# A change to a kernel

A Trainium2 kernel in raw Bass. Each change is traced through the code before it is run; then its result is given, and at the end why.

## The inputs

From the reference program:

~~~python
kernel_name = 'mk_perceiver_d1_seqx_r4_c2b384'
~~~

The reference program's inputs, by name, type and shape:

~~~text
x: float32 [32, 32, 256]
ctx_1024: float32 [32, 257, 256]
L0_xattn_Wq: float32 [256, 256]
L0_xattn_bq: float32 [256]
L0_xattn_Wk: float32 [256, 256]
L0_xattn_bk: float32 [256]
L0_xattn_Wv: float32 [256, 256]
L0_xattn_bv: float32 [256]
L0_attn_Wq: float32 [256, 1024]
L0_attn_Wk: float32 [256, 1024]
L0_attn_Wv: float32 [256, 1024]
L0_attn_Wo: float32 [1024, 256]
L0_attn_W_feat: float32 [64, 128]
L0_ffn_w1: float32 [1024, 256]
L0_ffn_w2: float32 [256, 1024]
~~~

## The kernel

This version passes the check below. Parts that the changes do not touch are left out, as marked.

~~~python
from contextlib import ExitStack
import concourse.bass as bass
import numpy as np
from concourse import mybir
F32 = mybir.dt.float32
F32R = mybir.dt.float32r
BF16 = mybir.dt.bfloat16
ALU = mybir.AluOpType
ACT = mybir.ActivationFunctionType
AX = mybir.AxisListType
P = 128
B, T, D = 32, 32, 256
L = 257
NG = B * T // P
BG = P // T
PT = 2 * T
DC = D // P
H, HD, NF = 16, 64, 128
E = H * HD
HALF_E = E // 2
PAIRS = H // 2
STEPS = 2 * PAIRS
HALF = NG // 2
TOK = HALF * P
VW = HD + 1
HID = 4 * D
HC = HID // P
LN_EPS, DEN_EPS, Q_EPS = 1e-5, 1e-6, 1e-5
ROUND = 12582912.0
CB = 3
LAST = NG - 1
def build(nc, x, ctx, ctxT, xWq, bq, xWk, bk, xWvT, bv, aWq, aWk, aWv, aWo, Wf, w1T, w2T,
          ident_d, mask_d, seq_d, out):
    with ExitStack() as stack:
        def sem(name):
            return stack.enter_context(nc.semaphore(name))
        def bank(name, shape, dt=F32):
            return stack.enter_context(nc.psum_tensor(name, shape, dt))
        base = (nc.sbuf_base + 63) // 64 * 64
        size = {F32: 4, F32R: 4, BF16: 2}
        class Region:
            def __init__(self, at):
                self.at = at
            def take(self, name, shape, dt=F32):
                t = nc.alloc_sbuf_tensor_at(name, shape, dt, offset=self.at)
                self.at += (int(np.prod(shape[1:])) * size[dt] + 31) // 32 * 32
                return t
        keep = Region(base)
        res = keep.take("res", [P, NG, D])
        nT_hi = keep.take("nT_hi", [P, DC, NG * P], F32R)
        nT_lo = keep.take("nT_lo", [P, DC, NG * P], F32R)
        wp_raw = keep.take("wp_raw", [P, 2, DC, P])
        w1q = keep.take("w1q", [P, DC, HID], BF16)
        w2q = keep.take("w2q", [P, HC, D], BF16)
        ident = keep.take("ident", [P, P])
        identb = keep.take("identb", [P, P], BF16)
        mask = keep.take("mask", [P, PT])
        feat = keep.take("feat", [P, NF])
        feat_hi = keep.take("feat_hi", [P, NF], F32R)
# ... lines 60 to 71 left out
        qsc = keep.take("qsc", [P, 8, NG])
        den = keep.take("den", [P, 2, 2 * HALF])
        rden = keep.take("rden", [P, 2, 2 * HALF])
        bqk = keep.take("bqk", [P, 4, DC])
        spare = keep.take("spare", [P, 2])
        v_aug = Region(keep.at)
        keep_v = v_aug
        va = keep_v.take("va", [P, NG, H, VW])
        z = Region(keep_v.at)
        phi = [[[z.take(f"phi{h}{t}{hd}", [P, TOK]) for hd in range(2)] for t in range(2)] for h in range(2)]
        wv_hi = keep_v.take("wv_hi", [P, DC, E], F32R)
        wv_lo = keep_v.take("wv_lo", [P, DC, E], F32R)
        ctx_at = keep_v.at
        z = Region(ctx_at)
        cT = [z.take(f"cT{i}", [P, DC, BG, L]) for i in range(CB)]
        cn = [z.take(f"cn{i}", [P, BG, 2, D]) for i in range(CB)]
        end_ctx = z.at
        z = Region(ctx_at)
        y = z.take("y", [P, NG, E])
        wo = z.take("wo", [P, HC, D])
        wo_hi = z.take("wo_hi", [P, HC, D], F32R)
        work_at = max(end_ctx, z.at)
        z2 = Region(work_at)
        x_hi = [[z2.take(f"x_hi{h}{t}", [P, TOK], F32R) for t in range(2)] for h in range(2)]
        x_lo = [[z2.take(f"x_lo{h}{t}", [P, TOK], F32R) for t in range(2)] for h in range(2)]
        sq_hi = [[z2.take(f"sq_hi{h}{t}", [P, TOK], F32R) for t in range(2)] for h in range(2)]
        sq_lo = [[z2.take(f"sq_lo{h}{t}", [P, TOK], F32R) for t in range(2)] for h in range(2)]
        sq = [[z2.take(f"sq{h}{t}", [P, TOK]) for t in range(2)] for h in range(2)]
        w1_raw = z2.take("w1_raw", [P, DC, HID])
        w2_raw = z2.take("w2_raw", [P, HC, D])
        smk = [z2.take(f"smk{h}", [P, 2 * HALF, PT]) for h in range(2)]
        z = Region(work_at)
        wv_raw = z.take("wv_raw", [P, DC, E])
        xwq = z.take("xwq", [P, DC, D])
        xwk = z.take("xwk", [P, DC, D])
        xwv = z.take("xwv", [P, DC, D])
        bvb = z.take("bvb", [P, D])
        m_hi = z.take("m_hi", [P, DC, D], F32R)
        m_lo = z.take("m_lo", [P, DC, D], F32R)
        v1b = z.take("v1b", [P, D + 2])
        xn = z.take("xn", [P, HALF, D])
        xT_hi = z.take("xT_hi", [P, DC, TOK], F32R)
        xT_lo = z.take("xT_lo", [P, DC, TOK], F32R)
        qkT = [z.take(f"qkT{i}", [P, DC, TOK]) for i in range(2)]
        prob = [z.take(f"prob{i}", [P, L + 3]) for i in range(2)]
        pT = z.take("pT", [P, 2, P])
        cl = z.take("cl", [P, NG, D])
        z.at = max(z.at, z2.at - 2 * size[F32] * 2 * HALF * PT)
        xn2 = [z.take(f"xn2_{i}", [P, D]) for i in range(2)]
        z.at = max(z.at, z2.at)
        xwv_hi = z.take("xwv_hi", [P, DC, D], F32R)
        xwv_lo = z.take("xwv_lo", [P, DC, D], F32R)
        av = z.take("av", [P, D])
        avT_hi = z.take("avT_hi", [P, DC, P], F32R)
        avT_lo = z.take("avT_lo", [P, DC, P], F32R)
        wo_lo = Region(z2.at).take("wo_lo", [P, HC, D], F32R)
        z3 = Region(work_at)
        yT_hi = [z3.take(f"yT_hi{i}", [P, HC, P], F32R) for i in range(2)]
        yT_lo = [z3.take(f"yT_lo{i}", [P, HC, P], F32R) for i in range(2)]
        xn3 = z3.take("xn3", [P, D])
        xr3 = z3.take("xr3", [P, D])
        aq = z3.take("aq", [P, D], BF16)
        aqT = z3.take("aqT", [P, DC, P], BF16)
        hid = [z3.take(f"hid{i}", [P, HID]) for i in range(2)]
        hr = z3.take("hr", [P, HID])
        hq = z3.take("hq", [P, HID], BF16)
        hqT = z3.take("hqT", [P, HC, P], BF16)
        hr_last = z3.take("hr_last", [P, HID])
        hqT_last = z3.take("hqT_last", [P, HC, P], BF16)
        fin = [z3.take(f"fin{i}", [P, D]) for i in range(2)]
        top = max(z.at, z2.at, z3.at)
        assert top <= nc.sbuf_usable_end, (top, nc.sbuf_usable_end)
        b0, b1, b2, b3 = (bank(f"b{i}", [P, 512]) for i in range(4))
        b45 = bank("b45", [P, 2, 512])
        b67 = bank("b67", [P, 2, 512])
        b4, b5, b6, b7 = b45[:, 0, :], b45[:, 1, :], b67[:, 0, :], b67[:, 1, :]
        def load_last(eng, b, g0, g1):
            eng.dma_start(cl[T * b:T * (b + 1), g0:g1, :], ctx[:, 2 * P, :].rearrange(
                "(g b) d -> b g d", b=BG)[b:b + 1, g0:g1].broadcast_to([T, g1 - g0, D])
                ).then_inc(ld_cl[(g0 + 1) // 2], 16)
        def qk_bank(j, m):
            return (b7, b6)[m][:, 0:D] if j < 2 else b7[:, m * D:(m + 1) * D]
        def out_bank(g):
            return b2[:, 0:D] if g == LAST - 1 else b7[:, 0:D]
        def proj_bank(s, t):
            return ((b5, b7), (b4, b6))[s][t] if s < 2 else (b0, b1)[t][:]
        ld_x = [sem(f"ld_x{i}") for i in range(3)]
        ld_cl = [sem(f"ld_cl{i}") for i in range(3)]
        ld_m, ld_bq, ld_bk, ld_ident, ld_bv = (sem(n) for n in ("ld_m", "ld_bq", "ld_bk", "ld_ident", "ld_bv"))
        ld_c, ld_wv, ld_xwv, ld_w1, ld_w2, ld_qk, ld_wo = (
            sem(n) for n in ("ld_consts", "ld_wv", "ld_xwv", "ld_w1", "ld_w2",
                             "ld_qk", "ld_wo"))
        ld_cT = [sem(f"ld_cT{i}") for i in range(CB)]
# ... lines 165 to 171 left out
        wv_h, wv_l = sem("wv_h"), sem("wv_l")
        split1, w_sum, w_bc, w_scale, w_half, w_low, w_quant = (
            sem(n) for n in ("split1", "w_sum", "w_bc", "w_scale", "w_half", "w_low", "w_quant"))
        ln_var = [sem(f"ln_var{i}") for i in range(3)]
        ln_rstd = [sem(f"ln_rstd{i}") for i in range(3)]
        ln_out = [sem(f"ln_out{i}") for i in range(3)]
        t_sum = sem("t_sum")
        xT_mm, xT_h, xT_l = sem("xT_mm"), sem("xT_h"), sem("xT_l")
        qk_mm, qk_cp = sem("qk_mm"), sem("qk_cp")
        sc_mm, sc_bias, sc_exp = sem("sc_mm"), sem("sc_bias"), sem("sc_exp")
        pT_mm, pT_cp = sem("pT_mm"), sem("pT_cp")
        av_mm, av_cp, avT_mm, avT_h, avT_l = (sem(n) for n in ("av_mm", "av_cp", "avT_mm", "avT_h", "avT_l"))
        wv_mm, x1_cp = sem("wv_mm"), sem("x1_cp")
        nT_mm, nT_h, nT_l = sem("nT_mm"), sem("nT_h"), sem("nT_l")
        v_mm, v_cp = sem("v_mm"), sem("v_cp")
        w_split, wo_split = sem("w_split"), sem("wo_split")
        a_mm = sem("a_mm")
        x_h, x_l = sem("x_h"), sem("x_l")
        sq_f, sq_h, sq_l = sem("sq_f"), sem("sq_h"), sem("sq_l")
        f_mm, f_exp = sem("f_mm"), sem("f_exp")
        s_mm, s_mask = sem("s_mm"), sem("s_mask")
        n_mm, n_den, n_rden, n_y = (sem(n) for n in ("n_mm", "n_den", "n_rden", "n_y"))
        out_scale = [sem(f"out_scale{i}") for i in range(2)]
        yT_mm, yT_a, yT_d, o_mm, x2_cp = (sem(n) for n in ("yT_mm", "yT_a", "yT_d", "o_mm", "x2_cp"))
        a_scale, ar_r, aq_r, aqT_mm, aqT_cp = (sem(n) for n in ("a_scale", "ar_r", "aq_r", "aqT_mm", "aqT_cp"))
        h_mm, h_act, h_scale, hr_r, hq_r, hqT_mm, hqT_cp, f2_mm, fin_r = (
            sem(n) for n in ("h_mm", "h_act", "h_scale", "hr_r", "hq_r", "hqT_mm", "hqT_cp", "f2_mm", "fin_r"))
        hr_d, hT_mm, hT_a, hT_d = (sem(n) for n in ("hr_d", "hT_mm", "hT_a", "hT_d"))
        block = stack.enter_context(nc.Block())
        @block.sync
        def _(sp):
            def load_cT(g):
                if g >= CB:
                    sp.wait_ge(sc_mm, g - CB + 1)
                sp.dma_start(cT[g % CB][:], ctxT[:, BG * g:BG * (g + 1), :].rearrange(
                    "(c p) b k -> p c b k", p=P)).then_inc(ld_cT[g % CB], 16)
            def load_cn(g):
                if g >= CB:
                    sp.wait_ge(av_mm, g - CB + 1)
                sp.dma_start(cn[g % CB][:], ctx[BG * g:BG * (g + 1), 0:2 * P, :].rearrange(
                    "b (p c) d -> p b c d", c=2)).then_inc(ld_cn[g % CB], 16)
            def load_pair(p):
                for t, w in enumerate((aWq, aWk)):
                    sp.dma_start(wp_raw[:, t], w.rearrange("(c p) n -> p c n", p=P)[:, :, p * P:(p + 1) * P]
                                 ).then_inc(ld_qk, 16)
            def load_x(n, g0, g1):
                sp.dma_start(res[:, g0:g1, :], x.rearrange("(g p) d -> p g d", p=P)[:, g0:g1, :]).then_inc(ld_x[n], 16)
            load_x(0, 0, 2)
            sp.dma_start(xwk[:], xWk.rearrange("(c p) d -> p c d", p=P)).then_inc(ld_m, 16)
            load_x(1, 2, 4)
            load_cT(0)
            load_cn(0)
            sp.dma_start(cT[1][:], ctxT[:, BG:2 * BG, :].rearrange("(c p) b k -> p c b k", p=P)).then_inc(ld_cT[1], 16)
            load_x(2, 4, NG)
            sp.dma_start(cn[1][:], ctx[BG:2 * BG, 0:2 * P, :].rearrange("b (p c) d -> p b c d", c=2)
                         ).then_inc(ld_cn[1], 16)
            sp.dma_start(cT[2][:], ctxT[:, 2 * BG:3 * BG, :].rearrange("(c p) b k -> p c b k", p=P)
                         ).then_inc(ld_cT[2], 16)
            sp.dma_start(cn[2][:], ctx[2 * BG:3 * BG, 0:2 * P, :].rearrange("b (p c) d -> p b c d", c=2)
                         ).then_inc(ld_cn[2], 16)
            for b in range(BG):
                load_last(sp, b, 2, 4)
            load_cT(3)
            sp.dma_start(wv_raw[:], aWv.rearrange("(c p) n -> p c n", p=P)).then_inc(ld_wv, 16)
            load_cn(3)
            load_cT(4)
            for b in range(BG):
                load_last(sp, b, 4, NG)
            load_cn(4)
            for g in range(5, NG):
                if g == NG - 2:
                    load_pair(0)
                    sp.dma_start(mask[:], mask_d).then_inc(ld_c, 16)
                    sp.dma_start(feat[0:HD, :], Wf).then_inc(ld_c, 16)
                    sp.dma_start(feat[HD:P, :], Wf).then_inc(ld_c, 16)
                load_cT(g)
                load_cn(g)
            sp.wait_ge(av_cp, NG)
            sp.dma_start(w1_raw[:], w1T.rearrange("(c p) n -> p c n", p=P)).then_inc(ld_w1, 16)
            sp.dma_start(w2_raw[:], w2T.rearrange("(c p) n -> p c n", p=P)).then_inc(ld_w2, 16)
            sp.dma_start(wo[:], aWo.rearrange("(c p) n -> p c n", p=P)).then_inc(ld_wo, 16)
            for p in range(1, PAIRS):
                sp.wait_ge(w_split, p * 4)
                load_pair(p)
            outv = out.rearrange("(g p) d -> g p d", p=P)
            for g in range(NG):
                sp.wait_ge(fin_r, g + 1)
                sp.dma_start(outv[g], fin[g % 2][:]).then_inc(stored[g % 2], 16)
            for s in stored:
                sp.wait_ge(s, 16 * NG // 2)
        @block.gpsimd
        def _(pool):
            nc.gpsimd.memset(ones[:], 1.0).then_inc(setup_pool, 1)
            nc.gpsimd.memset(va[:, :, :, HD:VW], 1.0).then_inc(setup_pool, 1)
            def x_rstd(j):
                pool.wait_ge(ln_var[0], j + 1)
                nc.gpsimd.tensor_tensor(lnr[:, 0, 2 * j:2 * j + 2], lnv[:, 0, 2 * j:2 * j + 2],
                                        mh[:, 0:2], ALU.pow).then_inc(ln_rstd[0], 1)
            def add_bias(g):
                pool.wait_ge(ln_out[0], g + 1)
                if g == 0:
                    pool.wait_ge(ld_bv, 16)
                nc.gpsimd.tensor_tensor(res[:, g, :], res[:, g, :], bvb[:], ALU.add).then_inc(res_b, 1)
            def rstd(n, g):
                pool.wait_ge(ln_var[n], g + 1)
                nc.gpsimd.tensor_tensor(lnr[:, n, g:g + 1], lnv[:, n, g:g + 1], mh[:, 0:1],
                                        ALU.pow).then_inc(ln_rstd[n], 1)
            pool.wait_ge(setup_dve, 1)
            x_rstd(0)
            x_rstd(1)
            pool.wait_ge(ln_out[0], 4)
            pool.wait_ge(ld_xwv, 16)
            nc.gpsimd.tensor_copy(xwv_hi[:], xwv[:]).then_inc(split1, 1)
            pool.wait_ge(split1, 1)
            for c in range(DC):
                nc.gpsimd.tensor_tensor(xwv_lo[:, c], xwv[:, c], xwv_hi[:, c].bitcast(F32),
# ... lines 288 to 291 left out
            def split_pair(p, waits):
                pool.wait_ge(ld_qk, p * 32 + 32)
                for t in range(2):
                    if waits is not None:
                        pool.wait_ge(a_mm, waits + t)
                    nc.gpsimd.tensor_copy(wp_hi[:, t], wp_raw[:, t]).then_inc(w_split, 1)
                    pool.wait_ge(w_split, p * 4 + 2 * t + 1)
                    nc.gpsimd.tensor_tensor(wp_lo[:, t], wp_raw[:, t], wp_hi[:, t].bitcast(F32),
                                            ALU.subtract).then_inc(w_split, 1)
            for g in range(NG):
# ... lines 302 to 304 left out
                if g < 4:
                    pool.wait_ge(ln_out[1], g + 1)
                if g == 0:
                    add_bias(3)
# ... lines 309 to 313 left out
            def squares_low(s):
                for t in range(2):
                    pool.wait_ge(sq_f, 2 * s + t + 1)
                    pool.wait_ge(sq_h, 2 * s + t + 1)
                    if s >= 2:
                        pool.wait_ge(f_mm, 4 * (s - 2) + 2 * t + 2)
                    nc.gpsimd.tensor_tensor(sq_lo[s % 2][t][:], sq[s % 2][t][:], sq_hi[s % 2][t][:].bitcast(F32),
                                            ALU.subtract).then_inc(sq_l, 1)
            def quantise_w(k):
                n, at = k // 4, slice(512 * (k % 4), 512 * (k % 4 + 1))
                raw = (w1_raw, w2_raw)[n][:].rearrange("p c n -> p (c n)")[:, at]
                dst = (w1q, w2q)[n][:].rearrange("p c n -> p (c n)")[:, at]
                if k == 0:
                    pool.wait_ge(w_half, 2)
                nc.gpsimd.tensor_scalar(dst, raw, wsum[:, 6 + n:7 + n], None, ALU.is_lt).then_inc(w_low, 1)
                pool.wait_ge(w_low, 2 * k + 1)
                nc.gpsimd.tensor_scalar(raw, raw, wsum[:, 4 + n:5 + n], None, ALU.is_gt).then_inc(w_low, 1)
                pool.wait_ge(w_low, 2 * k + 2)
                nc.gpsimd.tensor_tensor(dst, raw, dst, ALU.subtract).then_inc(w_quant, 1)
            def split_wo(k):
                if k == 0:
                    pool.wait_ge(ld_wo, 16)
                at = slice(2 * k, 2 * k + 2)
                nc.gpsimd.tensor_copy(wo_hi[:, at], wo[:, at]).then_inc(wo_split, 1)
                pool.wait_ge(wo_split, 2 * k + 1)
                nc.gpsimd.tensor_tensor(wo_lo[:, at], wo[:, at], wo_hi[:, at].bitcast(F32),
                                        ALU.subtract).then_inc(wo_split, 1)
            for s in range(STEPS):
                if s % 2 == 1 and s // 2 + 1 < PAIRS:
                    split_pair(s // 2 + 1, 2 * s + 1)
                squares_low(s)
                if s in (2, 4, 6, 8):
                    split_wo(s // 2 - 1)
                if s % 2 == 0 and s >= 4:
                    quantise_w(s // 2 - 2)
            quantise_w(6)
            quantise_w(7)
            def round_a(g):
                pool.wait_ge(a_scale, g + 1)
                if g >= 1:
                    pool.wait_ge(aq_r, g)
                nc.gpsimd.tensor_scalar(xr3[:], xn3[:], qsc[:, 2, g:g + 1], ROUND, ALU.mult, ALU.add).then_inc(ar_r, 1)
            def round_h(g):
                pool.wait_ge(h_scale, g + 1)
                if g >= 1:
                    pool.wait_ge(hq_r, g)
                nc.gpsimd.tensor_scalar(hr[:], hid[g % 2][:], qsc[:, 6, g:g + 1], ROUND, ALU.mult,
                                        ALU.add).then_inc(hr_r, 1)
            def output_scale(k, n, g, ready):
                pool.wait_ge(ready, g + 1)
                nc.gpsimd.tensor_tensor(qsc[:, k + 3, g:g + 1], qsc[:, k + 1, g:g + 1], wsum[:, 2 + n:3 + n],
                                        ALU.mult).then_inc(out_scale[n], 1)
            for i in range(NG + 1):
                if i < NG:
# ... lines 368 to 376 left out
        def _(act):
            def copy(dst, src):
                return nc.scalar.activation(dst, src, ACT.Copy)
            def xT(j):
                act.wait_ge(xT_mm, j + 1)
                if j >= 2:
                    act.wait_ge(qk_mm, 2 * j - 2)
                copy(xT_hi[:, :, (j % 2) * 2 * P:(j % 2 + 1) * 2 * P], b5.rearrange("p (c n) -> p c n", c=DC)
                     ).then_inc(xT_h, 1)
            def qk(j):
                at = (j % 2) * 2 * P
                for m in range(DC):
                    act.wait_ge(qk_mm, 2 * j + m + 1 if j < 2 else 2 * j + 2)
                    if j == 0 and m == 0:
                        act.wait_ge(u_cp, 1)
                    nc.scalar.activation(qkT[j // 2][:, m, at:at + 2 * P], qk_bank(j, m), ACT.Identity,
                                         bias=bqk[:, 2, m:m + 1]).then_inc(qk_cp, 1)
            def exp(g):
                act.wait_ge(sc_bias, g + 1)
                if g >= 2:
                    act.wait_ge(pT_mm, g - 1)
                    act.wait_ge(av_cp, g - 1)
                nc.scalar.activation(prob[g % 2][:, 0:L], b1[:, 0:L], ACT.Exp, bias=sm[:, 2, g:g + 1],
                                     accum_out=sm[:, 3, g:g + 1]).then_inc(sc_exp, 1)
            def pTc(g):
                act.wait_ge(pT_mm, g + 1)
                if g >= 1:
                    act.wait_ge(av_mm, g)
                copy(pT[:], b3[:, 0:2 * P]).then_inc(pT_cp, 1)
            def avT(g):
                act.wait_ge(avT_mm, g + 1)
                if g >= 1:
                    act.wait_ge(wv_mm, g)
                copy(avT_hi[:], b4[:, D:2 * D]).then_inc(avT_h, 1)
            def nT(g):
                act.wait_ge(nT_mm, g + 1)
                copy(nT_hi[:, :, g * P:(g + 1) * P], b3[:, D:2 * D]).then_inc(nT_h, 1)
            def vcopy(g, hh):
                act.wait_ge(v_mm, 2 * g + hh + 1)
                if g == 0:
                    act.wait_ge(setup_pool, 2)
                copy(va[:, g, hh * 8:hh * 8 + 8, 0:HD], (b2[:], b6)[hh].rearrange("p (h d) -> p h d", d=HD)
                     ).then_inc(v_cp, 1)
            def weight_sum(n, raw, junk_out, load):
                act.wait_ge(load, 16)
                nc.scalar.activation(junk_out, raw, ACT.Abs, accum_out=wsum[:, n:n + 1]).then_inc(w_sum, 1)
            def squares(s, *ts):
                for t in ts or (0, 1):
                    act.wait_ge(a_mm, s * 2 + 1 + t)
                    if s >= 2:
                        act.wait_ge(sq_l, 2 * (s - 2) + t + 1)
                        act.wait_ge(f_mm, 4 * (s - 2) + 2 * t + 2)
                    nc.scalar.activation(sq[s % 2][t][:], proj_bank(s, t), ACT.Square).then_inc(sq_f, 1)
                    nc.scalar.activation(sq_hi[s % 2][t][:], proj_bank(s, t), ACT.Square).then_inc(sq_h, 1)
            def split_wv(hh):
                if hh == 0:
                    act.wait_ge(ld_wv, 16)
                cols = slice(HALF_E * hh, HALF_E * (hh + 1))
                copy(wv_hi[:, :, cols], wv_raw[:, :, cols]).then_inc(wv_h, 1)
# ... lines 436 to 440 left out
            for b in range(BG):
                load_last(act, b, 0, 2)
            act.dma_start(bvb[:], bv.rearrange("(a d) -> a d", a=1).broadcast_to([P, D])).then_inc(ld_bv, 16)
            act.wait_ge(m_mm, 1)
            copy(m_hi[:], b4.rearrange("p (c d) -> p c d", c=DC)).then_inc(m_h, 1)
# ... lines 446 to 475 left out
            def features(s, *ts):
                if s >= 2:
                    act.wait_ge(s_mm, s - 1)
                for t in ts or (0, 1):
                    for a in range(2):
                        act.wait_ge(f_mm, 4 * s + 2 * t + a + 1)
                        nc.scalar.activation(phi[s % 2][t][a][:], (b2, b3)[a][:], ACT.Exp).then_inc(f_exp, 1)
            for i in range(1, STEPS + 1):
                if i == 1:
                    features(0, 0)
                if i < STEPS:
                    squares(i)
                if i == 1:
# ... lines 489 to 491 left out
                if i == 1:
                    weight_sum(0, w1_raw[:], w1q[:], ld_w1)
                if i == 2:
                    weight_sum(1, w2_raw[:], w2q[:], ld_w2)
            def yTc(g, c):
                if g >= 2:
                    act.wait_ge(o_mm, g - 1)
                act.wait_ge(yT_mm, 2 * g + c + 1)
                copy(yT_hi[g % 2][:, 4 * c:4 * c + 4, :], (b0, b1)[c][:]).then_inc(yT_a, 1)
            def cast_a(g):
                act.wait_ge(ar_r, g + 1)
                if g >= 1:
                    act.wait_ge(aqT_mm, g)
                nc.scalar.activation(aq[:], xr3[:], ACT.Copy, bias=-ROUND).then_inc(aq_r, 1)
            def aqTc(g):
                act.wait_ge(aqT_mm, g + 1)
                if g >= 1:
                    act.wait_ge(h_mm, 2 * g)
                copy(aqT[:], b3[:].bitcast(BF16)[:, 0:D]).then_inc(aqT_cp, 1)
            def gelu(g):
                if g >= 2:
                    act.wait_ge(hr_r, g - 1)
                act.wait_ge(out_scale[0], g + 1)
                for c in range(2):
                    act.wait_ge(h_mm, 2 * g + c + 1)
                    nc.scalar.activation(hid[g % 2][:, 512 * c:512 * c + 512], b45[:, c, :], ACT.Gelu,
                                         scale=qsc[:, 3, g:g + 1]).then_inc(h_act, 1)
            def cast_h(g):
                act.wait_ge(hr_r, g + 1)
                if g >= 1:
                    act.wait_ge(hqT_mm, g)
                nc.scalar.activation(hq[:], hr[:], ACT.Copy, bias=-ROUND).then_inc(hq_r, 1)
            def hqTc(g):
                act.wait_ge(hqT_mm, g + 1)
                if g >= 1:
                    act.wait_ge(f2_mm, g)
                copy(hqT[:], b6.bitcast(BF16)).then_inc(hqT_cp, 1)
            def late_hqTc(g, c):
                act.wait_ge(hT_mm, 2 * (g - LAST + 1) + c + 1)
                if g < LAST:
                    act.wait_ge(f2_mm, g)
                nc.scalar.activation((hqT, hqT_last)[g - LAST + 1][:, 4 * c:4 * c + 4, :],
                                     (b0[:], b1[:], b4)[2 * (g - LAST + 1) + c], ACT.Copy, bias=-ROUND
                                     ).then_inc(hT_a, 1)
            nc.scalar.activation(spare[:], ones[:, 0:2], ACT.Gelu)
            yTc(0, 0)
            yTc(0, 1)
            act.wait_ge(s_mask, STEPS)
            for i in range(NG + 1):
                if i + 1 < NG:
                    yTc(i + 1, 0)
                if 0 <= i - 1 < LAST:
                    cast_a(i - 1)
                    aqTc(i - 1)
                if 0 <= i - 3 < LAST - 1:
                    hqTc(i - 3)
                if i + 1 < NG:
                    yTc(i + 1, 1)
                if 0 <= i - 1 < NG:
                    gelu(i - 1)
                if 0 <= i - 2 < LAST - 1:
                    cast_h(i - 2)
            late_hqTc(LAST - 1, 0)
            late_hqTc(LAST - 1, 1)
            late_hqTc(LAST, 0)
        @block.vector
        def _(dve):
            count = [0]
            def link(ins):
                count[0] += 1
                ins.then_inc(dve_step, 1)
                dve.wait_ge(dve_step, count[0])
            def mark(ins):
                count[0] += 1
                ins.then_inc(dve_step, 1)
            def settle():
                dve.wait_ge(dve_step, count[0])
# ... lines 569 to 577 left out
            def normalise(dst, n, g):
                dve.wait_ge(ln_rstd[n], g // 2 + 1 if n == 0 else g + 1)
                return nc.vector.tensor_scalar(dst, res[:, g, :], lnm[:, n, g, 0:1], lnr[:, n, g:g + 1],
                                               ALU.subtract, ALU.mult)
            def x_norm(g):
                if g >= HALF:
                    dve.wait_ge(xT_mm, (g - HALF) // 2 + 1)
                    dve.wait_ge(t_sum, g - HALF + 1)
                normalise(xn[:, g % HALF, :], 0, g).then_inc(ln_out[0], 1)
            def xT(j):
                dve.wait_ge(xT_h, j + 1)
                if j >= 2:
                    dve.wait_ge(qk_mm, 2 * j - 2)
                at = slice((j % 2) * 2 * P, (j % 2 + 1) * 2 * P)
                nc.vector.tensor_tensor(xT_lo[:, :, at], b5.rearrange("p (c n) -> p c n", c=DC),
                                        xT_hi[:, :, at].bitcast(F32), ALU.subtract).then_inc(xT_l, 1)
            def t_dot(g):
                dve.wait_ge(ln_out[0], g + 1)
                dve.wait_ge(xT_mm, g // 2 + 1)
                nc.vector.tensor_tensor_reduce(xn[:, g % HALF, :], xn[:, g % HALF, :], v1b[:, 0:D], 1.0, 0.0, ALU.mult,
                                               ALU.add, sm[:, 6, g:g + 1]).then_inc(t_sum, 1)
            def t_bias(j):
                t_dot(2 * j)
                t_dot(2 * j + 1)
                dve.wait_ge(t_sum, 2 * j + 2)
                link(nc.vector.tensor_scalar(sm[:, 5, 2 * j:2 * j + 2], sm[:, 6, 2 * j:2 * j + 2],
                                             v1b[:, D:D + 1], None, ALU.add))
# ... lines 605 to 625 left out
            def avT(g):
                dve.wait_ge(avT_h, g + 1)
                if g >= 1:
                    dve.wait_ge(wv_mm, g)
                nc.vector.tensor_tensor(avT_lo[:], b4[:, D:2 * D], avT_hi[:].bitcast(F32),
                                        ALU.subtract).then_inc(avT_l, 1)
            def softmax_bias(g):
                dve.wait_ge(sc_mm, g + 1)
                link(nc.vector.tensor_reduce(sm[:, 0, g:g + 1], b1[:, 0:L], AX.X, ALU.max))
                link(nc.vector.tensor_tensor(sm[:, 1, g:g + 1], sm[:, 0, g:g + 1], sm[:, 5, g:g + 1], ALU.add))
                nc.vector.tensor_tensor(sm[:, 2, g:g + 1], sm[:, 5, g:g + 1], sm[:, 1, g:g + 1],
                                        ALU.subtract).then_inc(sc_bias, 1)
            def avc(g):
                dve.wait_ge(av_mm, g + 1)
                if g >= 1:
                    dve.wait_ge(avT_mm, g)
                if g in (0, 2, 4):
                    dve.wait_ge(ld_cl[g // 2], 16 * BG)
                nc.vector.scalar_tensor_tensor(out=av[:], in0=cl[:, g, :], scalar=prob[g % 2][:, L - 1:L],
                                               in1=b4[:, 0:D], op0=ALU.mult, op1=ALU.add).then_inc(av_cp, 1)
            def x1(g):
                dve.wait_ge(wv_mm, g + 1)
                dve.wait_ge(res_b, g + 1)
                nc.vector.scalar_tensor_tensor(out=res[:, g, :], in0=b0[:, 0:D], scalar=sm[:, 4, g:g + 1],
                                               in1=res[:, g, :], op0=ALU.mult, op1=ALU.add).then_inc(x1_cp, 1)
            def x2_norm(g):
                if g >= 2:
                    dve.wait_ge(nT_mm, g - 1)
                normalise(xn2[g % 2][:], 1, g).then_inc(ln_out[1], 1)
            def nT(g):
                dve.wait_ge(nT_h, g + 1)
                nc.vector.tensor_tensor(nT_lo[:, :, g * P:(g + 1) * P], b3[:, D:2 * D].rearrange("p (c n) -> p c n", c=DC),
                                        nT_hi[:, :, g * P:(g + 1) * P].bitcast(F32), ALU.subtract).then_inc(nT_l, 1)
            def inverse_sum(g):
                dve.wait_ge(sc_exp, g + 1)
                mark(nc.vector.reciprocal(sm[:, 4, g:g + 1], sm[:, 3, g:g + 1]))
            def weight_scales():
                dve.wait_ge(w_bc, 1)
                nc.vector.tensor_scalar(wsum[:, 2:4], b5[:, 508:510], 1.0 / (D * HID), Q_EPS, ALU.mult,
                                        ALU.max).then_inc(w_scale, 1)
                dve.wait_ge(w_scale, 1)
                for at, half in ((4, 0.5), (6, -0.5)):
                    nc.vector.tensor_scalar(wsum[:, at:at + 2], wsum[:, 2:4], half, None, ALU.mult).then_inc(w_half, 1)
            def copies(s, *ts):
                for t in ts or (0, 1):
                    dve.wait_ge(sq_h, 2 * s + t + 1)
                    if s >= 2:
                        dve.wait_ge(f_mm, 4 * (s - 2) + 2 * t + 2)
                    nc.vector.tensor_copy(x_hi[s % 2][t][:], proj_bank(s, t)).then_inc(x_h, 1)
                    dve.wait_ge(x_h, 2 * s + t + 1)
                    nc.vector.tensor_tensor(x_lo[s % 2][t][:], proj_bank(s, t), x_hi[s % 2][t][:].bitcast(F32),
                                            ALU.subtract).then_inc(x_l, 1)
            def split_features():
                link(nc.vector.tensor_copy(feat_hi[:], feat[:]))
                mark(nc.vector.tensor_tensor(feat_lo[:], feat[:], feat_hi[:].bitcast(F32), ALU.subtract))
            def split_wv_low(hh, c):
                dve.wait_ge(wv_h, hh + 1)
                cols = slice(HALF_E * hh, HALF_E * (hh + 1))
                nc.vector.tensor_tensor(wv_lo[:, c, cols], wv_raw[:, c, cols], wv_hi[:, c, cols].bitcast(F32),
                                        ALU.subtract).then_inc(wv_l, 1)
# ... lines 686 to 720 left out
                    x_norm(4)
                    x_norm(5)
                if i == 2:
                    split_wv_low(0, 0)
                    split_wv_low(0, 1)
                if i == 3:
                    x_norm(6)
                    x_norm(7)
                if i == 6:
                    nc.vector.tensor_copy(identb[:], ident[:]).then_inc(id_cp, 1)
                    dve.wait_ge(ld_c, 48)
                    split_features()
                if i == NG + 1:
                    copies(0, 1)
            def masked(s):
                dve.wait_ge(s_mm, s + 1)
                if s >= 2:
                    dve.wait_ge(n_mm, s - 1)
                nc.vector.tensor_tensor(
                    smk[s % 2][:], b45[:, s % 2, :].rearrange("p (g n) -> p g n", n=PT),
                    mask[:].rearrange("p (a n) -> p a n", a=1).broadcast_to([P, 2 * HALF, PT]),
                    ALU.mult).then_inc(s_mask, 1)
            def outputs(s):
                h, pair = s % 2, s // 2
                dve.wait_ge(n_mm, s + 1)
                acc = b67[:, :, 0:HALF * VW].rearrange("p a (g n) -> p a g n", n=VW)
                d4 = den[:, h, :].rearrange("p (a g o) -> p a g o", a=2, o=1)
                nc.vector.tensor_scalar(d4, acc[:, :, :, HD:VW], DEN_EPS, None, ALU.add).then_inc(n_den, 1)
                dve.wait_ge(n_den, s + 1)
                nc.vector.reciprocal(rden[:, h, :], den[:, h, :]).then_inc(n_rden, 1)
                dve.wait_ge(n_rden, s + 1)
                for a in range(2):
                    nc.vector.tensor_tensor(
                        y[:, HALF * h:HALF * (h + 1), pair * P + a * HD:pair * P + (a + 1) * HD], acc[:, a, :, 0:HD],
                        rden[:, h, HALF * a:HALF * (a + 1)].rearrange("p (g o) -> p g o", o=1).broadcast_to([P, HALF, HD]),
                        ALU.mult).then_inc(n_y, 1)
            for i in range(1, STEPS):
                copies(i)
                if i == 4:
                    weight_scales()
                if i >= 2:
                    masked(i - 2)
                if i >= 3:
                    outputs(i - 3)
            def yTc(g, c):
                if g >= 2:
                    dve.wait_ge(o_mm, g - 1)
                dve.wait_ge(yT_a, 2 * g + c + 1)
                nc.vector.tensor_tensor(yT_lo[g % 2][:, 4 * c:4 * c + 4, :].rearrange("p c n -> p (c n)"),
                                        (b0, b1)[c][:], yT_hi[g % 2][:, 4 * c:4 * c + 4, :].bitcast(F32).rearrange(
                                            "p c n -> p (c n)"), ALU.subtract).then_inc(yT_d, 1)
            masked(STEPS - 2)
            outputs(STEPS - 3)
            outputs(STEPS - 2)
            masked(STEPS - 1)
            yTc(0, 0)
            yTc(0, 1)
            outputs(STEPS - 1)
            def x2(g):
                dve.wait_ge(o_mm, g + 1)
                nc.vector.tensor_tensor(res[:, g, :], b2[:, 0:D], res[:, g, :], ALU.add).then_inc(x2_cp, 1)
                dve.wait_ge(x2_cp, g + 1)
                stats(2, g, g + 1)
            def scales(k, g, ready):
                link(nc.vector.tensor_scalar(qsc[:, k + 1, g:g + 1], qsc[:, k, g:g + 1], Q_EPS, 1.0 / 127.0,
                                             ALU.max, ALU.mult))
                nc.vector.reciprocal(qsc[:, k + 2, g:g + 1], qsc[:, k + 1, g:g + 1]).then_inc(ready, 1)
            def quant_a(g):
# ... lines 789 to 791 left out
                dve.wait_ge(ln_out[2], g + 1)
                link(nc.vector.tensor_reduce(qsc[:, 0, g:g + 1], xn3[:], AX.X, ALU.max, apply_absolute_value=True))
                scales(0, g, a_scale)
                if g == LAST:
                    dve.wait_ge(a_scale, g + 1)
                    dve.wait_ge(aq_r, g)
                    nc.vector.tensor_scalar(xr3[:], xn3[:], qsc[:, 2, g:g + 1], ROUND, ALU.mult,
                                            ALU.add).then_inc(ar_r, 1)
            def late_aqTc(g):
                dve.wait_ge(aqT_mm, g + 1)
                dve.wait_ge(h_mm, 2 * g)
                nc.vector.tensor_scalar(aqT[:], b3[:, 0:D].rearrange("p (c n) -> p c n", n=P), -ROUND, None,
                                        ALU.add).then_inc(aqT_cp, 1)
            def quant_h(g):
                dve.wait_ge(h_act, 2 * g + 2)
                link(nc.vector.tensor_reduce(qsc[:, 4, g:g + 1], hid[g % 2][:], AX.X, ALU.max,
                                             apply_absolute_value=True))
                scales(4, g, h_scale)
                if g == LAST:
                    dve.wait_ge(h_scale, g + 1)
                    for c in range(2):
                        at = slice(512 * c, 512 * c + 512)
                        nc.vector.tensor_scalar(hr_last[:, at], hid[g % 2][:, at], qsc[:, 6, g:g + 1], ROUND, ALU.mult,
                                                ALU.add).then_inc(hr_d, 1)
            def late_hqTc():
                dve.wait_ge(hT_mm, 4)
                nc.vector.tensor_scalar(hqT_last[:, HC // 2:HC, :], b5.rearrange("p (c n) -> p c n", n=P), -ROUND, None,
                                        ALU.add).then_inc(hT_d, 1)
            def final(g):
                dve.wait_ge(f2_mm, g + 1)
                dve.wait_ge(out_scale[1], g + 1)
                if g >= 2:
                    dve.wait_ge(stored[g % 2], 16 * (g // 2))
                nc.vector.scalar_tensor_tensor(out=fin[g % 2][:], in0=out_bank(g), scalar=qsc[:, 7, g:g + 1],
                                               in1=res[:, g, :], op0=ALU.mult, op1=ALU.add).then_inc(fin_r, 1)
            for i in range(NG):
                if i < 3:
# ... lines 829 to 849 left out
        def _(pe):
            def three(acc, l_hi, l_lo, r_hi, r_lo, first, last):
                pe.matmul(acc, l_hi, r_lo, start=first, stop=False)
                pe.matmul(acc, l_lo, r_hi, start=False, stop=False)
                return pe.matmul(acc, l_hi, r_hi, start=False, stop=last)
            def warm(n):
                for _ in range(n):
                    pe.matmul(b2[:, D:D + P], ones[:], ones[:], start=True, stop=True)
# ... lines 858 to 865 left out
            def bias_u():
                pe.wait_ge(ld_bq, 16)
                for m in range(DC):
                    for c in range(DC):
                        mm = pe.matmul(b2[:, 2 * m:2 * m + 2], xwk[:, c, m * P:(m + 1) * P],
                                       bqk[:, 0, c:c + 1].broadcast_to([P, 2]), start=(c == 0), stop=(c == DC - 1))
                mm.then_inc(u_mm, 1)
# ... lines 873 to 917 left out
            def pTt(g):
                pe.wait_ge(sc_exp, g + 1)
                if g >= 1:
                    pe.wait_ge(pT_cp, g)
                if g >= 2:
                    pe.wait_ge(nT_l, g - 1)
                for c in range(2):
                    mm = pe.transpose(b3[:, c * P:(c + 1) * P], prob[g % 2][:, c:2 * P:2], ident[:])
                mm.then_inc(pT_mm, 1)
# ... lines 927 to 936 left out
            def avTt(g):
                pe.wait_ge(av_cp, g + 1)
                if g >= 1:
                    pe.wait_ge(avT_l, g)
                for c in range(DC):
                    mm = pe.transpose(b4[:, D + c * P:D + (c + 1) * P], av[:, c * P:(c + 1) * P], ident[:])
                mm.then_inc(avT_mm, 1)
# ... lines 944 to 953 left out
            def nT(g):
                pe.wait_ge(ln_out[1], g + 1)
                pe.wait_ge(pT_cp, min(g + 2, NG))
                if g >= 1:
                    pe.wait_ge(nT_l, g)
                for c in range(DC):
                    mm = pe.transpose(b3[:, D + c * P:D + (c + 1) * P], xn2[g % 2][:, c * P:(c + 1) * P], ident[:])
                mm.then_inc(nT_mm, 1)
            def values(g, hh):
                pe.wait_ge(nT_l, g + 1)
# ... lines 964 to 973 left out
            def project(s, h, ts=(0, 1)):
                for t in ts:
                    if s >= 2 and h == 0:
                        pe.wait_ge(w_split, 2 * s + 2 * t + 2)
                    for c in range(DC):
                        mm = three(proj_bank(s, t), wp_hi[:, t, c, :], wp_lo[:, t, c, :],
                                   nT_hi[:, c, TOK * h:TOK * (h + 1)], nT_lo[:, c, TOK * h:TOK * (h + 1)],
                                   c == 0, c == DC - 1)
                    mm.then_inc(a_mm, 1)
# ... lines 983 to 1024 left out
            def exponents(s, t):
                h = s % 2
                pe.wait_ge(x_l, 2 * s + t + 1)
                pe.wait_ge(sq_l, 2 * s + t + 1)
                terms = ((feat_hi, x_hi[h][t]), (feat_lo, x_hi[h][t]), (feat_hi, x_lo[h][t]),
                         (neg_half, sq_hi[h][t]), (neg_half, sq_lo[h][t]))
                for n, (w, v) in enumerate(terms):
                    for a in range(2):
                        if n == 0 and 4 * s + 2 * t + a >= 2:
                            pe.wait_ge(f_exp, 4 * s + 2 * t + a - 1)
                        rows = slice(HD * a, HD * (a + 1))
                        mm = pe.matmul((b2, b3)[a][:], w[rows, :], v[rows, :], start=(n == 0), stop=(n == 4))
                        if n == 4:
                            mm.then_inc(f_mm, 1)
            def attention(s):
                h = s % 2
                pe.wait_ge(f_exp, 4 * s + 4)
                if s >= 2:
                    pe.wait_ge(s_mask, s - 1)
                for a in range(2):
                    for g in range(HALF):
                        for b in range(P // PT):
                            at = slice(g * P + b * PT, g * P + (b + 1) * PT)
                            mm = pe.matmul(b45[PT * b:PT * (b + 1), h, (a * HALF + g) * PT:(a * HALF + g + 1) * PT],
                                           phi[h][1][a][:, at], phi[h][0][a][:, at], start=True, stop=True)
                mm.then_inc(s_mm, 1)
            def numerators(s):
                h, pair = s % 2, s // 2
                pe.wait_ge(s_mask, s + 1)
                if s >= 1:
                    pe.wait_ge(n_y, 2 * s)
                for g in range(HALF):
                    for b, a in ((0, 0), (1, 1), (0, 1), (1, 0)):
                        keys = slice(PT * b, PT * (b + 1))
                        mm = pe.matmul(b67[keys, a, g * VW:(g + 1) * VW], smk[h][keys, a * HALF + g, :],
                                       va[keys, HALF * h + g, pair * 2 + a, :], start=True, stop=True)
                mm.then_inc(n_mm, 1)
            pe.wait_ge(v_cp, 2 * NG - 1)
            exponents(0, 0)
            pe.wait_ge(v_cp, 2 * NG)
            project(1, 1)
            exponents(0, 1)
            for i in range(2, STEPS):
                if i > 2:
                    pe.wait_ge(x_l, 2 * i)
                    pe.wait_ge(sq_h, 2 * i)
                project(i, i % 2)
                if i == 4:
                    pe.wait_ge(w_sum, 2)
                    pe.wait_ge(s_mask, 2)
                    pe.matmul(b5[:, 508:510], ones[:], wsum[:, 0:2], start=True, stop=True).then_inc(w_bc, 1)
                exponents(i - 1, 0)
                if i == 2:
                    pe.wait_ge(x_l, 4)
                if i == 5:
                    pe.wait_ge(w_scale, 1)
                attention(i - 2)
                if i >= 3:
                    numerators(i - 3)
                exponents(i - 1, 1)
            def yTt(g, c):
                pe.wait_ge(n_y, 4 * PAIRS - 2 if g < HALF else 4 * PAIRS)
                if g >= 1:
                    pe.wait_ge(yT_d, 2 * g - 1 + c)
                for k in range(4):
                    mm = pe.transpose((b0, b1)[c][:, k * P:(k + 1) * P], y[:, g, (4 * c + k) * P:(4 * c + k + 1) * P],
                                      ident[:])
                mm.then_inc(yT_mm, 1)
            exponents(STEPS - 1, 0)
            attention(STEPS - 2)
            numerators(STEPS - 3)
            exponents(STEPS - 1, 1)
            numerators(STEPS - 2)
            attention(STEPS - 1)
            yTt(0, 0)
            yTt(0, 1)
            numerators(STEPS - 1)
            def project_out(g):
                if g == 0:
                    pe.wait_ge(wo_split, 8)
                if g >= 1:
                    pe.wait_ge(x2_cp, g)
                for c in range(HC):
                    if c % 4 == 0:
                        pe.wait_ge(yT_d, 2 * g + 1 + c // 4)
                    mm = three(b2[:, 0:D], yT_hi[g % 2][:, c, :], yT_lo[g % 2][:, c, :], wo_hi[:, c, :],
                               wo_lo[:, c, :], c == 0, c == HC - 1)
                mm.then_inc(o_mm, 1)
            def aqTt(g):
# ... lines 1114 to 1116 left out
                for c in range(DC):
                    at = slice(c * P, (c + 1) * P)
                    if g < LAST:
                        mm = pe.transpose(b3[:].bitcast(BF16)[:, at], aq[:, at], identb[:])
# ... lines 1121 to 1123 left out
            def layer1(g):
                pe.wait_ge(aqT_cp, g + 1)
                if g == 0:
                    pe.wait_ge(w_quant, 4)
                for hh in range(2):
                    if g >= 1:
# ... lines 1130 to 1134 left out
            def hqTt(g):
                pe.wait_ge(hq_r, g + 1)
                if g >= 1:
                    pe.wait_ge(hqT_cp, g)
                for c in range(HC):
                    mm = pe.transpose(b6.bitcast(BF16)[:, c * P:(c + 1) * P], hq[:, c * P:(c + 1) * P], identb[:])
                mm.then_inc(hqT_mm, 1)
# ... lines 1142 to 1153 left out
            def layer2(g):
                if g == 0:
                    pe.wait_ge(w_quant, 8)
                if g < LAST - 1:
                    pe.wait_ge(hqT_cp, g + 1)
# ... lines 1159 to 1172 left out
            def keep_warm(n):
                pe.wait_ge(hqT_cp, LAST - 1)
                for _ in range(n):
                    pe.matmul(b6[:, 0:P], ones[:], ones[:], start=True, stop=True)
# ... lines 1177 to 1200 left out
def kernel(**inputs):
# ... lines 1202 to 1220 left out
    for name, v in data.items():
        v = np.ascontiguousarray(v)
        arrays[f"in_{name}"] = v
        args[name] = nc.dram_tensor(f"in_{name}", v.shape, F32, kind="ExternalInput").ap()
    args["out"] = nc.dram_tensor("out", (B * T, D), F32, kind="ExternalOutput").ap()
# ... lines 1226 to 1229 left out
~~~

## The check

Each version is built for the chip and then run in the instruction-level simulator with its race detector on. The run must end, and the outputs must be finite and agree with the reference within bounds. A version can fail by a data race, a semaphore race, a deadlock, NaN or inf, wrong values, a read of memory that it has not written, or a refusal by the build. The simulator fills memory that was never written with NaN and refuses most reads of bytes that still belong to an earlier tile.

## Change 1, to the kernel above

~~~diff
--- before.py
+++ after.py
@@ -97,9 +97,10 @@
         sq_hi = [[z2.take(f"sq_hi{h}{t}", [P, TOK], F32R) for t in range(2)] for h in range(2)]
         sq_lo = [[z2.take(f"sq_lo{h}{t}", [P, TOK], F32R) for t in range(2)] for h in range(2)]
         sq = [[z2.take(f"sq{h}{t}", [P, TOK]) for t in range(2)] for h in range(2)]
+        wo_lo = Region(z2.at).take("wo_lo", [P, HC, D], F32R)
         w1_raw = z2.take("w1_raw", [P, DC, HID])
         w2_raw = z2.take("w2_raw", [P, HC, D])
-        smk = [z2.take(f"smk{h}", [P, 2 * HALF, PT]) for h in range(2)]
+        smk = [z2.take(f"smk{h}", [P, 2 * HALF, P // PT, PT]) for h in range(2)]
         z = Region(work_at)
         wv_raw = z.take("wv_raw", [P, DC, E])
         xwq = z.take("xwq", [P, DC, D])
@@ -116,15 +117,13 @@
         prob = [z.take(f"prob{i}", [P, L + 3]) for i in range(2)]
         pT = z.take("pT", [P, 2, P])
         cl = z.take("cl", [P, NG, D])
-        z.at = max(z.at, z2.at - 2 * size[F32] * 2 * HALF * PT)
+        z.at = max(z.at, z2.at - 2 * size[F32] * 2 * HALF * P)
         xn2 = [z.take(f"xn2_{i}", [P, D]) for i in range(2)]
-        z.at = max(z.at, z2.at)
         xwv_hi = z.take("xwv_hi", [P, DC, D], F32R)
         xwv_lo = z.take("xwv_lo", [P, DC, D], F32R)
         av = z.take("av", [P, D])
         avT_hi = z.take("avT_hi", [P, DC, P], F32R)
         avT_lo = z.take("avT_lo", [P, DC, P], F32R)
-        wo_lo = Region(z2.at).take("wo_lo", [P, HC, D], F32R)
         z3 = Region(work_at)
         yT_hi = [z3.take(f"yT_hi{i}", [P, HC, P], F32R) for i in range(2)]
         yT_lo = [z3.take(f"yT_lo{i}", [P, HC, P], F32R) for i in range(2)]
@@ -189,7 +188,7 @@
         x_h, x_l = sem("x_h"), sem("x_l")
         sq_f, sq_h, sq_l = sem("sq_f"), sem("sq_h"), sem("sq_l")
         f_mm, f_exp = sem("f_mm"), sem("f_exp")
-        s_mm, s_mask = sem("s_mm"), sem("s_mask")
+        s_mm, s_mask, s_zero = sem("s_mm"), sem("s_mask"), sem("s_zero")
         n_mm, n_den, n_rden, n_y = (sem(n) for n in ("n_mm", "n_den", "n_rden", "n_y"))
         out_scale = [sem(f"out_scale{i}") for i in range(2)]
         yT_mm, yT_a, yT_d, o_mm, x2_cp = (sem(n) for n in ("yT_mm", "yT_a", "yT_d", "o_mm", "x2_cp"))
@@ -333,6 +332,7 @@
             def split_wo(k):
                 if k == 0:
                     pool.wait_ge(ld_wo, 16)
+                    pool.wait_ge(w_quant, 4)
                 at = slice(2 * k, 2 * k + 2)
                 nc.gpsimd.tensor_copy(wo_hi[:, at], wo[:, at]).then_inc(wo_split, 1)
                 pool.wait_ge(wo_split, 2 * k + 1)
@@ -342,8 +342,8 @@
                 if s % 2 == 1 and s // 2 + 1 < PAIRS:
                     split_pair(s // 2 + 1, 2 * s + 1)
                 squares_low(s)
-                if s in (2, 4, 6, 8):
-                    split_wo(s // 2 - 1)
+                if s in (11, 12, 13, 14):
+                    split_wo(s - 11)
                 if s % 2 == 0 and s >= 4:
                     quantise_w(s // 2 - 2)
             quantise_w(6)
@@ -536,7 +536,7 @@
             nc.scalar.activation(spare[:], ones[:, 0:2], ACT.Gelu)
             yTc(0, 0)
             yTc(0, 1)
-            act.wait_ge(s_mask, STEPS)
+            act.wait_ge(s_mask, 2 * STEPS)
             for i in range(NG + 1):
                 if i + 1 < NG:
                     yTc(i + 1, 0)
@@ -736,10 +736,17 @@
                 dve.wait_ge(s_mm, s + 1)
                 if s >= 2:
                     dve.wait_ge(n_mm, s - 1)
-                nc.vector.tensor_tensor(
-                    smk[s % 2][:], b45[:, s % 2, :].rearrange("p (g n) -> p g n", n=PT),
-                    mask[:].rearrange("p (a n) -> p a n", a=1).broadcast_to([P, 2 * HALF, PT]),
-                    ALU.mult).then_inc(s_mask, 1)
+                for b in range(P // PT):
+                    keys = slice(PT * b, PT * (b + 1))
+                    nc.vector.tensor_tensor(
+                        smk[s % 2][keys, :, b, :], b45[keys, s % 2, :].rearrange("p (g n) -> p g n", n=PT),
+                        mask[keys].rearrange("p (a n) -> p a n", a=1).broadcast_to([PT, 2 * HALF, PT]),
+                        ALU.mult).then_inc(s_mask, 1)
+            def clear_scores():
+                dve.wait_ge(nT_h, NG)
+                for h in range(2):
+                    for b in range(P // PT):
+                        nc.vector.memset(smk[h][PT * b:PT * (b + 1), :, 1 - b, :], 0.0).then_inc(s_zero, 1)
             def outputs(s):
                 h, pair = s % 2, s // 2
                 dve.wait_ge(n_mm, s + 1)
@@ -756,6 +763,8 @@
                         ALU.mult).then_inc(n_y, 1)
             for i in range(1, STEPS):
                 copies(i)
+                if i == 1:
+                    clear_scores()
                 if i == 4:
                     weight_scales()
                 if i >= 2:
@@ -1040,7 +1049,7 @@
                 h = s % 2
                 pe.wait_ge(f_exp, 4 * s + 4)
                 if s >= 2:
-                    pe.wait_ge(s_mask, s - 1)
+                    pe.wait_ge(s_mask, 2 * (s - 1))
                 for a in range(2):
                     for g in range(HALF):
                         for b in range(P // PT):
@@ -1050,14 +1059,17 @@
                 mm.then_inc(s_mm, 1)
             def numerators(s):
                 h, pair = s % 2, s // 2
-                pe.wait_ge(s_mask, s + 1)
+                pe.wait_ge(s_mask, 2 * s + 2)
+                if s == 0:
+                    pe.wait_ge(s_zero, 4)
                 if s >= 1:
                     pe.wait_ge(n_y, 2 * s)
-                for g in range(HALF):
-                    for b, a in ((0, 0), (1, 1), (0, 1), (1, 0)):
-                        keys = slice(PT * b, PT * (b + 1))
-                        mm = pe.matmul(b67[keys, a, g * VW:(g + 1) * VW], smk[h][keys, a * HALF + g, :],
-                                       va[keys, HALF * h + g, pair * 2 + a, :], start=True, stop=True)
+                for a in range(2):
+                    for g in range(HALF):
+                        for b in range(P // PT):
+                            mm = pe.matmul(b67[PT * b:PT * (b + 1), a, g * VW:(g + 1) * VW],
+                                           smk[h][:, a * HALF + g, b, :], va[:, HALF * h + g, pair * 2 + a, :],
+                                           start=True, stop=True)
                 mm.then_inc(n_mm, 1)
             pe.wait_ge(v_cp, 2 * NG - 1)
             exponents(0, 0)
@@ -1071,7 +1083,7 @@
                 project(i, i % 2)
                 if i == 4:
                     pe.wait_ge(w_sum, 2)
-                    pe.wait_ge(s_mask, 2)
+                    pe.wait_ge(s_mask, 4)
                     pe.matmul(b5[:, 508:510], ones[:], wsum[:, 0:2], start=True, stop=True).then_inc(w_bc, 1)
                 exponents(i - 1, 0)
                 if i == 2:
~~~

### Trace

**Step 1. The hunks in order.**
- Layout: `wo_lo` is now taken from `Region(z2.at)` ahead of `w1_raw`. Each `smk[h]` grows from [P,8,64] to [P,8,2,64].
- Layout of `z`: the pad before `xn2` uses P, and the later `max(z.at, z2.at)` is gone. `xwv_hi`, `xwv_lo`, `av`, `avT_hi` and `avT_lo` move down.
- New semaphore `s_zero`.
- Pool: `split_wo` waits for `w_quant` 4 and runs at s = 11..14.
- ACT: final wait on `s_mask` becomes 2*STEPS.
- DVE: `masked` becomes two instructions on 64 partitions each. `clear_scores` adds four memsets at i == 1.
- PE: `s_mask` counts double. `numerators` contracts over 128 rows and waits for `s_zero` 4 at s = 0.

**Step 2. Offsets from `work_at`, in `z2`.** The five families `x_hi`, `x_lo`, `sq_hi`, `sq_lo` and `sq` hold four tiles of 2048 bytes each, so 5 × 8192 = 40960. `Region(z2.at).take("wo_lo", ...)` advances only the temporary region. `wo_lo` is therefore 40960..49152, and `w1_raw` has the same range. `w2_raw` is 49152..57344, `smk0` 57344..61440 and `smk1` 61440..65536. The old `wo_lo` lay at 61440..69632.

**Step 3. Does `wo_lo` destroy live `w1_raw`?** On Pool, `quantise_w` runs k = 0, 1, 2, 3 at s = 4, 6, 8, 10, and those are the four chunks of w1. `split_wo(0)` runs at s = 11 after `pool.wait_ge(w_quant, 4)`. ACT's `weight_sum(0)` read w1_raw before `w_sum`, which PE's `w_bc` and then `w_scale` and `w_half` follow, and Pool waits for `w_half` 2. The alias with w1_raw is closed by the `w_quant` wait. The four splits give `wo_split` 8, the value `project_out(0)` needs.

**Step 4. Offsets in `z`.** wv_raw ends at 8192, xwq/xwk/xwv at 14336, bvb at 15360, m_hi/m_lo at 19456, v1b at 20512, xn at 24608, xT_hi/xT_lo at 32800, qkT at 40992, prob at 43104, pT at 44128 and cl at 52320. The pad gives 65536 − 8192 = 57344. `xn2` is 57344..59392, `xwv_hi` ..61440, `xwv_lo` ..63488, `av` ..64512, `avT_hi` ..65536 and `avT_lo` ..66560. Smk now covers xn2, both xwv halves, av and avT_hi.

**Step 5. Can `clear_scores` overwrite those too early?** It waits for `nT_h` 8. ACT issues that copy after `nT_mm` 8, and PE's nT(7) waited for `ln_out[1]` 8, so xn2's last reader has ended. DVE's x1(7) had waited for `wv_mm` 8, the last product shown to gate x1. The transpose of av preceded it through `avT_mm` and `avT_h`. These aliases are ordered by `dve.wait_ge(nT_h, NG)` and the chain behind it. The w1/w2 loads end at 57344, so they miss xn2.

**Step 6. Block-diagonal arithmetic.** For b = 0 the memset clears partitions 0..63 of block 1; for b = 1 it clears partitions 64..127 of block 0. `masked` fills partitions b of block b. The product with `smk[h][:, a*HALF+g, b, :]` and all 128 rows of `va` then adds zeros from the other half. Output is 64 partitions starting at 0 or 64, and the first use waits for `s_zero` 4. Later calls never rewrite the zero blocks. The values agree with the old form.

**Step 7. Counts.** `masked(s)` brings `s_mask` to 2s+2. `numerators(s)` waits for 2s+2. `attention(2)` waits for 2, the completion of masked(0). The `w_bc` wait of 4 covers masked(0) and masked(1). The ACT wait is 32 = 2 × 16. No count is unreachable. DVE's masked inputs are one PSUM and one SBUF tensor, both starting at partition 0 or 64, with fp32 throughout.

**Step 8. Offsets in `z3`, which also starts at `work_at`.** yT_hi and yT_lo end at 16384, xn3 at 17408, xr3 at 18432, aq at 18944, aqT at 19456, hid at 27648, hr at 31744, hq at 33792, hqT at 35840, hr_last at 39936 and hqT_last at 41984. `fin[0]` is 41984..43008 and `fin[1]` is 43008..44032. Does any of this meet the moved `wo_lo`? Each chunk of `wo_lo` is 1024 bytes: chunk 0 is 40960..41984, chunk 1 41984..43008 and chunk 2 43008..44032. So `fin[0]` is exactly `wo_lo[:, 1]` and `fin[1]` is exactly `wo_lo[:, 2]`; the upper half of `hqT_last` is `wo_lo[:, 0]`. Formerly these bytes held only w1_raw, dead by then.

**Step 9. Is `wo_lo` dead before `final(0)`?** `project_out(g)` reads `wo_lo[:, c, :]` for every g up to 7. `final(0)` writes `fin[0]` after `f2_mm` 1. ACT's order gives the timing: at i = 4 it runs `hqTc(1)`, which waits for `f2_mm` 1, before `yTc(5, 1)`. At i = 6 `hqTc(3)` waits for `f2_mm` 3 before `yTc(7, 1)`. Thus layer2(0) ends before project_out(5) can finish, and three layer2 results exist before project_out(7) can. The tail is a pipeline, and the first outputs are produced while wo_lo is still needed.

**Step 10. Does a wait order the two?** `final(g)` waits for `f2_mm`, `out_scale[1]` and `stored`; none counts a later `o_mm`. `project_out(g)` waits for `x2_cp` g and `yT_d`, not for `fin_r`. An f2_mm wait covers only those project_out calls that precede that layer2 on PE. Later calls depend on x2 and yTc, whose place relative to `final` sits in the partly hidden DVE loop. Even if some pairs were ordered by that loop, the write would then come first and the matmul would use output numbers as weight residuals. Layer1, layer2 and the loop bodies are left out, so the exact colliding pair is not named.

**Step 11. Weighing.** The zeroing, counts and w1_raw alias hold. The damage is `fin` over chunks 1 and 2 of `wo_lo`. DVE writes and PE reads in overlapping pipeline stages with no semaphore intended for them, so the detector should report a race first. Wrong values would follow if the loop happened to order every pair, unless the simulator refused the read of `wo_lo` first. The forecast is a data race on those SBUF bytes.

Verdict before the run: it fails with a data race (chance of passing: 4 in 100).

### Result

The version failed with a data race.

~~~text
RaceCondition: Single-core race (core 0)
WRITE(fin0_161) without proper synchronization with prior op READ(wo_lo_117) which is PE instruction #1628, but this WRITE is only synchronized with PE instructions through #1620.
Prior Instruction I-4340 :  PE Matmult out=[dt.float32@b2_set:[[512, 128], [1, 256]]] in=[dt.float32r@wo_lo_117_set+256:[[2048, 128], [1, 256]], dt.float32r@yT_hi0_146_set+128:[[1024, 128], [1, 128]]] start_tensor_calc=False stop_tensor_calc=False tile_size=(128, 128) tile_position=(0, 0) 
Current Instruction I-2089 : DVE TensorScalarPtr wait:S[out_scale1]>=1 out=[dt.float32@fin0_161_set:[[256, 128], [1, 256]]] in=[dt.float32@b67_set+512:[[1024, 128], [1, 256]], dt.float32@qsc_72_set+56:[[64, 128], [1, 1]], dt.float32@res_49_set:[[2048, 128], [1, 256]]] op0=AluOpType.mult reverse0=False op1=AluOpType.add reverse1=False apply_transpose=False is_tensor_scalar_addr=False is_scalar_tensor_tensor=True is_tensor_tensor_scan=False negate_second_output=False  update:S[fin_r]++1
~~~

## Trying a fix

Steps 8 to 10 found this fault. DVE's write `fin0_161` is `final(0)` into `fin[0]`, which lies on `wo_lo[:, 1]`. Matmult #1628 reads `wo_lo_117_set+256`, that same chunk, while the write is ordered only through PE instruction #1620. Disjoint bytes are the remedy; a wait would stall the tail pipeline, and one in `final(0)` for every `project_out` read could never be met: `project_out(7)` waits for `x2(6)`, which DVE runs after `final(0)`.

~~~diff
--- before.py
+++ after.py
@@ -98,5 +98,6 @@
         sq_lo = [[z2.take(f"sq_lo{h}{t}", [P, TOK], F32R) for t in range(2)] for h in range(2)]
         sq = [[z2.take(f"sq{h}{t}", [P, TOK]) for t in range(2)] for h in range(2)]
-        wo_lo = Region(z2.at).take("wo_lo", [P, HC, D], F32R)
+        low = Region(z2.at)
+        wo_lo = low.take("wo_lo", [P, HC, D], F32R)
         w1_raw = z2.take("w1_raw", [P, DC, HID])
         w2_raw = z2.take("w2_raw", [P, HC, D])
@@ -137,4 +138,5 @@
         hqT = z3.take("hqT", [P, HC, P], BF16)
         hr_last = z3.take("hr_last", [P, HID])
+        z3.at = max(z3.at, low.at)
         hqT_last = z3.take("hqT_last", [P, HC, P], BF16)
         fin = [z3.take(f"fin{i}", [P, D]) for i in range(2)]
~~~

`hqT_last` moves to 49152..51200 and `fin` to 51200..53248, so nothing in `z3` touches `wo_lo` at 40960..49152. Both now cover `w2_raw`, whose last use precedes `w_quant` 8, which `layer2(0)` awaits before `f2_mm`; `cl` ended far earlier. The top stays at 66560. The remaining risk is a second race hidden by the first, around the enlarged `smk`, whose older tenants have partly unprinted readers. A pass is expected. Chance of passing: 90 in 100.

The patched version passed the check.

The run confirms that moving the tiles cures the fault; the patched version was not run on a chip. It gives up the overlap of `wo_lo` with `hqT_last` and `fin`, leaves 39936..49152 unused in `z3` and adds no wait. `hqT_last` was not in the message, and no run tested its move alone. That a wait "would stall the tail pipeline" was neither run nor timed.

## Why change 1 failed

The rule comes from the code: where two tiles hold the same bytes, every read of the earlier one must be ordered before the first write of the other; where they are on different engines, by a wait or a chain of waits. `final(g)` waits for `f2_mm`, `out_scale[1]` and, from g = 2, `stored`, and none of these counts the later `project_out` reads. Before the change, distance protected the lines: the old `wo_lo` began above the end of `fin[1]`.

A chip would be exposed too: the architecture overview of the Trainium skill says that the engines run independently and that unsynchronised access to the same memory is a real hazard. Output numbers could be read as weight residuals (not run).

The trace in hindsight. Steps 8 to 10 decided it: the recounted offsets, `fin[0]` on `wo_lo[:, 1]`, and no `o_mm` count in `final`.

Step 8 is false in "Formerly these bytes held only w1_raw": by step 4's own offsets `qkT`, `prob` and `pT` of `z` also reach into 40960..44032, and `prob` alone covers most of `fin[0]`. They are dead by the tail, so the verdict does not turn on it.

Step 10 is false in "Even if some pairs were ordered by that loop, the write would then come first". `x2(g)` runs on DVE after `o_mm` g+1, so every `project_out` whose `x2` precedes `final(0)` has its read first. Only calls gated by a later DVE step (`x2`, or `yTc` through `yT_d`) would have the write first. Step 11 repeats this in "Wrong values would follow if the loop happened to order every pair"; that needs at least one write before a read, and the simulator would refuse such a read before any values were compared.

The position of `final(0)` rested on the left-out DVE loop; the message settles that at least one read is unordered. The g in that read is even and not 0: `final(0)` needs `x2(0)`, which waits for `o_mm` 1.

The patched version passed with every other hunk of the change in place, so the check found no second fault behind the first.

To carry over. When a buffer moves inside overlaid SBUF regions, add up the byte offsets of every region that starts at the same base, including those the diff does not touch. For each new overlap, find the wait, or the chain of waits and queue order, that puts the last read of the tile used first before the first write of the tile used next.
